# A change to a kernel

A Trainium2 kernel in raw Bass. Each change is traced through the code before it is run; then its result is given, and at the end why.

## The inputs

The reference program's inputs, by name, type and shape:

~~~text
L0_attn_x: float32 [4, 2048, 256]
L0_attn_c_attn_w: float32 [768, 256]
L0_attn_c_attn_b: float32 [768]
L0_attn_q2l_w: float32 [32, 16]
L0_attn_q2l_b: float32 [32]
L0_attn_kv2l_w: float32 [32, 16]
L0_attn_kv2l_b: float32 [32]
L0_attn_l2o_w: float32 [16, 32]
L0_attn_l2o_b: float32 [16]
L0_attn_wqk_w: float32 [32, 32]
L0_attn_wqk_b: float32 [32]
L0_attn_cproj_w: float32 [256, 256]
L0_attn_cproj_b: float32 [256]
L0_ffn_rw1: float32 [256, 1024]
L0_ffn_rb1: float32 [1024]
L0_ffn_rw2: float32 [1024, 8]
L0_ffn_rb2: float32 [8]
L0_ffn_ew1: float32 [8, 256, 1024]
L0_ffn_eb1: float32 [8, 1024]
L0_ffn_ew2: float32 [8, 1024, 256]
L0_ffn_eb2: float32 [8, 256]
~~~

## The kernel

This version passes the check below. Parts that the changes do not touch are left out, as marked.

~~~python
from contextlib import ExitStack
import numpy as np
import concourse.bass as bass
from concourse import mybir
F32 = mybir.dt.float32
F32R = mybir.dt.float32r
BF16 = mybir.dt.bfloat16
U32 = mybir.dt.uint32
ALU = mybir.AluOpType
ACT = mybir.ActivationFunctionType
AX = mybir.AxisListType
P = 128
B, T, C = 4, 2048, 256
N = B * T
H, HD, L = 16, 16, 32
HG = P // L
G = H // HG
CH = 512
NC = T // CH
TT = CH // P
KC = C // P
SLOTS = B * G
SCALE = float(L) ** -0.5
# ... lines 24 to 29 stand in the diff
        self.nc, self.ctx, self.stage = nc, ctx, stage
    def sb(self, name, shape, dt=F32):
        return self.ctx.enter_context(self.nc.sbuf_tensor(f"{self.stage}_{name}", shape, dt))
    def ps(self, name, shape, dt=F32):
        return self.ctx.enter_context(self.nc.psum_tensor(f"{self.stage}_{name}_bank", shape, dt))
    def sem(self, name):
        return self.ctx.enter_context(self.nc.semaphore(f"{self.stage}_{name}"))
def project_heads(nc, a, d):
    NU = NC * G
    LAG = 2
    OPS = 4
    with ExitStack() as ctx:
        s = Scope(nc, ctx, "proj")
        sb, ps, sem = s.sb, s.ps, s.sem
        cq = sb("cq", [64, G, C])
        ck = sb("ck", [64, G, C])
        wv = sb("wv", [P, KC, C])
# ... lines 47 to 70 left out
        turned = sb("turned", [P, 2, 3, CH])
# ... lines 72 to 77 left out
        v_tok = sb("v_tok", [P, 2, TT, H, L])
        lat = [[ps(f"lat{i}{x}", [P, CH]) for x in "qk"] for i in range(2)]
        fin_q = ps("fin_q", [P, CH])
        fin_k = ps("fin_k", [P, CH])
        v_ps = [ps(f"v{i}", [P, 2, C]) for i in range(2)]
        fold_in = sem("fold_in")
        consts_in = sem("consts_in")
# ... lines 85 to 106 left out
        for free in (q_done, k_full_done, *parts_out, *v_out):
            nc.sync.sem_inc(free, FREE)
        for free, buffers in ((fin_q_ready, OPS), (fin_k_ready, OPS), (parts_done, 2), (k_high_done, 2), (v_copied, 2)):
            nc.sync.sem_inc(free, buffers)
        block = ctx.enter_context(nc.Block())
        loads = [
# ... lines 113 to 122 left out
        def after(c, k):
            return c[0], c[1] + k
        def units(c, per, plus=0, bufs=1):
# ... lines 126 to 140 left out
        def _(pool):
            def load(chunk, buf):
                pool.dma_start(xt[:, buf], xt_src[chunk]).then_inc(xt_in[buf], 16)
            def low_x(c):
# ... lines 145 to 150 left out
                nc.gpsimd.tensor_tensor(x_low[:, buf], xt[:, buf], x_high[:, buf].bitcast(F32),
                                        ALU.subtract).then_inc(x_split, 1)
# ... lines 153 to 155 left out
            def step(c):
                if c[1] % G == 0 and has_chunk(c, 1):
                    low_x(after(c, G))
                for i in range(3):
                    pool.wait_ge(highs_done, units(c, 3, i + 1))
                    nc.gpsimd.tensor_tensor(op_low[:, c[1] % OPS, i], turned[:, c[1] % 2, i],
                                            op_high[:, c[1] % OPS, i].bitcast(F32), ALU.subtract).then_inc(lows_done, 1)
# ... lines 163 to 167 left out
        def _(sp):
            for dst, src in loads[:FOLD_LOADS]:
                sp.dma_start(dst, src).then_inc(fold_in, 16)
            for dst, src in loads[FOLD_LOADS:]:
                sp.dma_start(dst, src).then_inc(consts_in, 16)
# ... lines 173 to 177 left out
            with sp.Fori(0, B) as seq:
                slot = [sp.snap(seq * G + g) for g in range(G)]
                for r in range(NU):
                    chunk, g = divmod(r, G)
                    sp.wait_ge(parts_done, units((seq, r), 1, 1 + 2))
# ... lines 183 to 195 left out
        def _(pe):
# ... lines 197 to 211 left out
            def latents(c):
# ... lines 213 to 215 left out
                if c[1] >= 2:
                    pe.wait_ge(roped, units(c, 4, -4))
# ... lines 218 to 221 left out
            def finish(c):
                high, low = op_high[:, c[1] % OPS], op_low[:, c[1] % OPS]
                pe.wait_ge(lows_done, units(c, 3, 2))
                pe.wait_ge(q_done, units(c, 1, FREE))
                product(fin_q[:], [(w[:, i, :], x[:, i]) for i in range(2) for w, x in
                                   ((wqk_high, high), (wqk_high, low), (wqk_low, high))]).then_inc(fin_q_ready, 1)
                pe.wait_ge(lows_done, units(c, 3, 3))
                pe.wait_ge(k_full_done, units(c, 1, FREE))
                product(fin_k[:], [(rot_r[:], high[:, 2]), (rot_r[:], low[:, 2])]).then_inc(fin_k_ready, 1)
            def values(c):
                buf = c[1] // G % 2
                for pair in range(2):
                    pe.wait_ge(v_copied, chunks(c, 2, pair + 1))
                    for t in range(2):
                        at = slice((2 * pair + t) * P, (2 * pair + t + 1) * P)
# ... lines 237 to 250 left out
        def _(act):
            def high_x(c):
# ... lines 253 to 256 left out
                nc.scalar.activation(x_high[:, buf], xt[:, buf], ACT.Copy).then_inc(x_high_done, 1)
            def finish(c):
                par = c[1] % 2
                act.wait_ge(fin_q_ready, units(c, 1, 1 + OPS))
                act.wait_ge(parts_out[par], units(c, 16, FREE, bufs=2))
                act.wait_ge(parts_done, units(c, 1, 1))
                nc.scalar.activation(q_full[:, par], fin_q[:], ACT.Identity, bias=b_qk[:], scale=SCALE)
                nc.scalar.activation(parts[:, par, 0], fin_q[:], ACT.Identity, bias=b_qk[:],
                                     scale=SCALE).then_inc(q_done, 1)
                act.wait_ge(k_full_done, units(c, 1, 1 + FREE))
                nc.scalar.activation(parts[:, par, 2], k_full[:, par], ACT.Copy).then_inc(k_high_done, 1)
            def step(c):
                if c[1] % G == 0 and has_chunk(c, 1):
                    high_x(after(c, G))
                act.wait_ge(fin_k_ready, units(c, 1, 1))
                for i, roped_by in enumerate((1, 2, 4)):
                    act.wait_ge(roped, units(c, 4, roped_by))
                    nc.scalar.activation(op_high[:, c[1] % OPS, i], turned[:, c[1] % 2, i], ACT.Copy).then_inc(highs_done, 1)
                if c[1] >= LAG:
                    finish(after(c, -LAG))
            high_x((0, 0))
            act.wait_ge(consts_in, 16 * (len(loads) - FOLD_LOADS))
# ... lines 279 to 284 left out
        def _(dve):
# ... lines 286 to 288 left out
            nc.vector.memset(v_tok[:, :, :, :, HD:HD + 1], 1.0).then_inc(filled, 1)
# ... lines 290 to 295 left out
            for high, _, src in split:
                nc.vector.tensor_copy(high, src).then_inc(high_weights, 1)
            nc.vector.tensor_copy(rot_r[:], rot[:, 1]).then_inc(weights_ready, 1)
            for i, (high, low, src) in enumerate(split):
                dve.wait_ge(high_weights, i + 1)
                nc.vector.tensor_tensor(low, src, high.bitcast(F32), ALU.subtract).then_inc(weights_ready, 1)
            dve.wait_ge(consts_in, 16 * (len(loads) - FOLD_LOADS))
            nc.vector.tensor_scalar(b_q[:], fin_q[:, 0:G], b_small[:, 0:1], None, ALU.add).then_inc(weights_ready, 1)
            nc.vector.tensor_scalar(b_k[:], fin_q[:, G:2 * G], b_small[:, 1:2], None, ALU.add).then_inc(weights_ready, 1)
            dve.wait_ge(filled, 3)
            dve.wait_ge(weights_ready, WEIGHTS)
            def rope(c):
                g, par = c[1] % G, c[1] % 2
                at = slice(c[1] // G % NC * CH, (c[1] // G % NC + 1) * CH)
                outs = ((0, b_q, cos, turned[:, par, 0]), (0, b_q, sin, turned[:, par, 1]),
                        (1, b_k, cos, k_cos[:, c[1] % OPS]), (1, b_k, sin, turned[:, par, 2]))
                for i, (x, bias, table, dst) in enumerate(outs):
                    if i % 2 == 0:
                        dve.wait_ge(lat_ready, units(c, 2, x + 1))
                    if c[1] >= 2 and i != 2:
                        dve.wait_ge(lows_done, units(c, 3, -6 + (1, 2, None, 3)[i]))
                    nc.vector.scalar_tensor_tensor(dst, lat[par][x][:], bias[:, g:g + 1], table[:, at],
                                                   ALU.add, ALU.mult).then_inc(roped, 1)
            def finish(c):
                par = c[1] % 2
                dve.wait_ge(fin_k_ready, units(c, 1, 1 + OPS))
                dve.wait_ge(k_high_done, units(c, 1, 1))
                nc.vector.tensor_tensor(k_full[:, par], fin_k[:], k_cos[:, c[1] % OPS], ALU.add).then_inc(k_full_done, 1)
            def low_parts(c):
                par = c[1] % 2
                dve.wait_ge(q_done, units(c, 1, 1 + FREE))
                nc.vector.tensor_tensor(parts[:, par, 1], q_full[:, par], parts[:, par, 0].bitcast(F32), ALU.subtract)
                dve.wait_ge(k_high_done, units(c, 1, 1 + 2))
                nc.vector.tensor_tensor(parts[:, par, 3], k_full[:, par], parts[:, par, 2].bitcast(F32),
                                        ALU.subtract).then_inc(parts_done, 1)
            def values(c):
                buf = c[1] // G % 2
                for pair in range(2):
                    dve.wait_ge(v_ready, chunks(c, 2, pair + 1))
                    dve.wait_ge(v_out[buf], chunks(c, 16 * G, FREE, bufs=2))
                    for t in range(2):
                        last = nc.vector.tensor_tensor(
                            v_tok[:, buf, 2 * pair + t, :, 0:HD],
                            v_ps[pair][:, t, :].rearrange("p (h e) -> p h e", e=HD),
                            b_v[:].rearrange("p (h e) -> p h e", e=HD), ALU.add)
                    last.then_inc(v_copied, 1)
            def step(c):
                rope(c)
                if c[1] > LAG:
                    low_parts(after(c, -LAG - 1))
                if c[1] >= LAG:
                    finish(after(c, -LAG))
                if c[1] % G == G - 1:
                    values(c)
            run_units(dve, step)
            low_parts(after(LAST[0], -1))
            for c in LAST:
                finish(c)
                low_parts(c)
KS = [(p, c, kt) for p in range(2) for c in range(NC) for kt in range(TT * (c + 1))]
# ... lines 356 to 492 stand in the diff
                group, r = divmod(u, MUG)
                c, j, t, kb = MU[r]
                par = group % 2
# ... lines 496 to 606 stand in the diff
            nc.gpsimd.memset(k_st[3 * L:3 * L + 2].bitcast(F32), 1.0).then_inc(ones_set, 1)
            zero = pool.to_reg(0.0)
            with pool.Fori(0, ITS) as it:
                for k in range(NK):
                    p, c, kt = KS[k]
# ... lines 612 to 651 stand in the diff
                nc.vector.tensor_tensor(y[:, n % 2], turned[:, :, :, 0:HD],
# ... lines 653 to 679 stand in the diff
def mix_and_route(nc, a, d, keep_on_chip, early):
    NCH = B * NC
    ROUND = 4
    BODIES = (NCH - 1) // ROUND
    gather_idx, kept, top_vals = keep_on_chip
    with ExitStack() as ctx:
        s = Scope(nc, ctx, "mix")
        sb, ps, sem = s.sb, s.ps, s.sem
        l2o = sb("l2o", [P, 64])
        kv2l = sb("kv2l", [P, 64])
        kv2l_b = sb("kv2l_b", [P, 1])
        l2o_b = sb("l2o_b", [64, 1])
        cproj = sb("cproj", [64, G, C])
        cproj_b = sb("cproj_b", [P, C])
        rw1 = sb("rw1", [P, KC, HID])
        rw1_high = sb("rw1_high", [P, KC, HID], F32R)
        rw1_low = sb("rw1_low", [P, KC, HID], F32R)
        rb1 = sb("rb1", [P, MC])
        rw2 = sb("rw2", [P, MC, L])
        rb2 = sb("rb2", [P, TT, E])
        ident = sb("ident", [P, P])
        fold8 = sb("fold8", [P, E])
        before_f = sb("before_f", [P, P])
        before = sb("before", [P, P], BF16)
# ... lines 704 to 728 left out
        rest = sb("rest", [P, TT, E])
# ... lines 730 to 740 left out
        slot = sb("slot", [P, 2 * TT])
# ... lines 742 to 744 left out
        mix_ps = [ps(f"mix{i}", [P, 2, C]) for i in range(2)]
        xt_ps = [ps(f"xt{i}", [P, CH]) for i in range(2)]
        hid_ps = [ps(f"hid{i}", [P, CH]) for i in range(2)]
        l2_ps = ps("l2", [P, CH])
        small = ps("small", [P, 2, TT, E])
        fold_in = sem("fold_in")
        consts_in = sem("consts_in")
# ... lines 752 to 767 left out
        high_done = sem("high_done")
# ... lines 769 to 785 left out
        for free in (z_done, turned_copied, l2_copied, pos_read, *x1_out, hid_ready, logits_ready, x1_done,
                     hid_done, mixed, x1t_split):
            nc.sync.sem_inc(free, FREE)
        nc.sync.sem_inc(rows_free, ROUND)
        block = ctx.enter_context(nc.Block())
        loads = [
# ... lines 792 to 802 left out
        def after(c, k):
            return c[0], c[1] + k
        def count(c, per, plus=0, bufs=1):
            body, r = c
            return body * (ROUND // bufs * per) + (r // bufs * per + plus)
# ... lines 808 to 819 left out
        def _(sp):
# ... lines 821 to 827 left out
            for dst, src in loads[:FOLD_LOADS]:
                sp.dma_start(dst, src).then_inc(fold_in, 16)
            load(0, 0)
            for dst, src in loads[FOLD_LOADS:]:
                sp.dma_start(dst, src).then_inc(consts_in, 16)
# ... lines 833 to 841 left out
            def step(c):
# ... lines 843 to 851 left out
                if not is_first(c):
                    done = after(c, -1)
                    sp.wait_ge(scattered[done[1] % ROUND], count(done, 16 * 2 * TT, 16 * 2 * TT, bufs=ROUND))
                    sp.sem_inc(rows_free, 1)
# ... lines 856 to 859 left out
        def _(pool):
# ... lines 861 to 868 left out
            def bias(c):
# ... lines 870 to 873 left out
                nc.gpsimd.tensor_tensor(xb[:, sub], xr[:, sub], b_out[:].unsqueeze(1).broadcast_to([P, TT, C]),
                                        ALU.add).then_inc(biased, 1)
            def scatter(c):
                pool.wait_ge(slots_done, count(c, 1, 1))
                pool.sem_inc(scatter_due, 1)
# ... lines 879 to 896 left out
        def _(pe):
# ... lines 898 to 909 left out
            pe.wait_ge(consts_in, 16 * (len(loads) - FOLD_LOADS))
            def turn(source, wait_free, turned):
                for k in range(KC):
# ... lines 913 to 915 left out
                    last.then_inc(turned, 1)
# ... lines 917 to 988 left out
        def _(act):
            act.wait_ge(set_up, SET_UP)
            act.wait_ge(consts_in, 16 * (len(loads) - FOLD_LOADS))
            nc.scalar.activation(rw1_high[:], rw1[:], ACT.Copy).then_inc(rw1_split, 1)
# ... lines 993 to 996 left out
            def norm(c, tiles):
# ... lines 998 to 1001 left out
                for t in tiles:
                    nc.scalar.activation(x1[:, buf, t], z[:, sub, t], ACT.Identity, bias=shift[:, sub, t:t + 1],
                                         scale=rstd[:, sub, t:t + 1]).then_inc(x1_done, 1)
# ... lines 1005 to 1034 left out
        def _(dve):
# ... lines 1036 to 1141 left out
class ExpertOperands:
# ... lines 1143 to 1145 left out
        self.ident = s.sb("ident", [P, P])
# ... lines 1147 to 1153 left out
    def load_weights(self, sp, e, sub):
        for dst, src in ((self.w1[:, sub], self.a["ew1"][e].rearrange("(k p) n -> p k n", p=P)),
                         (self.w2[:, sub], self.a["ew2"][e].rearrange("(m p) n -> p m n", p=P))):
            sp.dma_start(dst, src).then_inc(self.w_in[sub], 16)
    def load_biases(self, sp, e, sub):
        for dst, src in ((self.b1[:, sub], self.a["eb1"][e]), (self.b2[:, sub], self.a["eb2"][e])):
            sp.dma_start(dst, src).then_inc(self.b_in[sub], 16)
    def load_first(self, sp):
        sp.dma_start(self.ident[:], self.a["ident"]).then_inc(self.ident_in, 16)
# ... lines 1163 to 1165 left out
def experts(nc, a, d, early):
    ITS = E // SUBS
    HALVES = SUBS * CAP // CH
    with ExitStack() as ctx:
        s = Scope(nc, ctx, "exp")
        sb, ps, sem = s.sb, s.ps, s.sem
        ident, w1, w2, b1, b2 = early.ident, early.w1, early.w2, early.b1, early.b2
# ... lines 1173 to 1188 left out
        turned = sem("turned")
# ... lines 1190 to 1199 left out
        for free in (turned_copied, eo_done, eo_ready, hid_ready, hid_done, *eo_out):
            nc.sync.sem_inc(free, FREE)
# ... lines 1202 to 1209 left out
        def _(sp):
# ... lines 1211 to 1214 left out
            def body(it, half, ahead, expert_ahead):
                for q in range(HALVES):
# ... lines 1217 to 1219 left out
                    if ahead is not None:
                        sp.wait_ge(turned, it * (KC * HALVES) + KC * (q + 1))
# ... lines 1222 to 1231 left out
            for i in range(2):
                sp.wait_ge(eo_out[i], 16 * ITS * HALVES // 2 + FREE)
        @block.tensor
        def _(pe):
            pe.wait_ge(ident_in, 16)
            def turn(it, q):
                pe.wait_ge(rows_in[q % HALVES], it * 16 + 16 * (q // HALVES + 1))
                for k in range(KC):
# ... lines 1240 to 1242 left out
                    last.then_inc(turned, 1)
# ... lines 1244 to 1278 left out
        def _(act):
            def high_weights(it, sub):
# ... lines 1281 to 1283 left out
                nc.scalar.activation(w1_high[:, sub], w1[:, sub], ACT.Copy).then_inc(weights_high, 1)
                nc.scalar.activation(w2_high[:, sub], w2[:, sub], ACT.Copy).then_inc(weights_high, 1)
            def rows_of(it, q):
                for k in range(KC):
                    act.wait_ge(turned, it * (KC * HALVES) + (KC * q + k + 1))
                    act.wait_ge(hid_ready, it * (MC * HALVES) + (max(MC * (q - 1), 0) + FREE))
                    nc.scalar.activation(rows_high[:, q % 2, k], xt_ps[k][:], ACT.Copy).then_inc(rows_high_done, 1)
# ... lines 1291 to 1308 left out
        def _(dve):
            def low_weights(it, sub):
                for i, (w, high, low) in enumerate(((w1, w1_high, w1_low), (w2, w2_high, w2_low))):
                    dve.wait_ge(weights_high, it * (2 * SUBS) + (2 * sub + i + 1))
                    nc.vector.tensor_tensor(low[:, sub % SUBS], w[:, sub % SUBS], high[:, sub % SUBS].bitcast(F32),
                                            ALU.subtract).then_inc(weights_split, 1)
            def rows_of(it, q):
                for k in range(KC):
                    dve.wait_ge(rows_high_done, it * (KC * HALVES) + (KC * q + k + 1))
                    nc.vector.tensor_tensor(rows_low[:, q % 2, k], xt_ps[k][:], rows_high[:, q % 2, k].bitcast(F32),
                                            ALU.subtract).then_inc(turned_copied, 1)
            def add_bias(it, q):
# ... lines 1321 to 1323 left out
                for i in range(2):
                    dve.wait_ge(eo_ready, it * (2 * HALVES) + (2 * q + i + 1 + FREE))
                    nc.vector.tensor_tensor(eo[:, q % 2, 2 * i:2 * i + 2], eo_ps[i][:],
                                            b2[:, q // 2].unsqueeze(1).broadcast_to([P, 2, C]), ALU.add).then_inc(eo_done, 1)
            def body(it, last):
                for q in range(HALVES):
                    for m in range(MC):
                        dve.wait_ge(hid_high_done, it * (MC * HALVES) + (MC * q + m + 1))
                        nc.vector.tensor_tensor(hid_low[:, m], hid[:, m % 2], hid_high[:, m].bitcast(F32),
                                                ALU.subtract).then_inc(hid_done, 1)
# ... lines 1334 to 1341 left out
def combine(nc, a, d, keep_on_chip, out):
    NCH = B * NC
    ITS = NCH // SUBS
    gather_idx, kept, top_vals = keep_on_chip
    with ExitStack() as ctx:
        s = Scope(nc, ctx, "fin")
        sb, sem = s.sb, s.sem
# ... lines 1349 to 1382 left out
        for free in (*stored, result_done):
            nc.sync.sem_inc(free, FREE)
# ... lines 1385 to 1387 left out
        def _(pool):
            pool.memset(eps[:], EPS).then_inc(set_up, 1)
            for ci in range(NCH):
                if ci >= SUBS:
                    pool.wait_ge(z_done, TT * (ci - 1))
                for kt in range(2 * TT):
                    pool.indirect_dma_start(
                        eo[:, ci % SUBS, kt, :], None, d["eo"],
                        bass.IndirectOffsetOnAxis(ap=gather_idx[:, ci, kt:kt + 1], axis=0),
                    ).then_inc(gathered[ci % SUBS], 16)
        @block.sync
        def _(sp):
            def load(ci, sub):
                sp.dma_start(x1[:, sub].rearrange("p t c -> p (t c)"), d["x1"][ci]).then_inc(x1_in[sub], 16)
            def body(it, ci, ahead):
                for sub in range(SUBS):
                    if ahead is not None:
# ... lines 1405 to 1410 left out
            with sp.Fori(0, ITS - 1) as it:
                body(it, [sp.snap(it * SUBS + i) for i in range(SUBS)], [sp.snap(it * SUBS + (SUBS + i)) for i in range(SUBS)])
            body(ITS - 1, [(ITS - 1) * SUBS + i for i in range(SUBS)], None)
            for i in range(SUBS):
                sp.wait_ge(stored[i], 16 * ITS + FREE)
        @block.scalar
        def _(act):
# ... lines 1418 to 1420 left out
            with act.Fori(0, ITS) as it:
                for sub in range(SUBS):
# ... lines 1423 to 1426 left out
                    for t in range(TT):
                        nc.scalar.activation(result[:, sub, t], z[:, sub, t], ACT.Identity, bias=shift[:, sub, t:t + 1],
                                             scale=rstd[:, sub, t:t + 1]).then_inc(result_done, 1)
        @block.vector
        def _(dve):
            first, second = top_vals[:, :, 0:TT], top_vals[:, :, TT:2 * TT]
            nc.vector.tensor_tensor(gap[:], second, first, ALU.subtract).then_inc(gap_done, 1)
            dve.wait_ge(ratio_done, 1)
            nc.vector.tensor_scalar(total[:], ratio[:], 1.0, None, ALU.add).then_inc(weights, 1)
# ... lines 1436 to 1443 left out
            with dve.Fori(0, ITS) as it:
                for sub in range(SUBS):
# ... lines 1446 to 1450 left out
                    for t in range(TT):
                        nc.vector.scalar_tensor_tensor(half_z[:, sub, t], eo[:, sub, t], w_here[:, sub, t:t + 1], x1[:, sub, t],
                                                       ALU.mult, ALU.add).then_inc(half_done, 1)
                    for t in range(TT):
                        dve.wait_ge(half_done, it * (SUBS * TT) + (TT * sub + t + 1))
                        nc.vector.scalar_tensor_tensor(z[:, sub, t], eo[:, sub, TT + t], w_here[:, sub, TT + t:TT + t + 1],
                                                       half_z[:, sub, t], ALU.mult, ALU.add).then_inc(z_done, 1)
# ... lines 1458 to 1460 left out
                    for t in range(TT):
                        dve.wait_ge(stats_done, it * (SUBS * TT) + (TT * sub + t + 1))
                        dve.sem_inc(aggr_due, 1)
                        nc.vector.bn_aggr(moments[:, sub, t], stats[:, sub, t]).then_inc(moments_done, 1)
                    dve.wait_ge(std_done, it * SUBS + (sub + 1))
                    nc.vector.reciprocal(rstd[:, sub], std[:, sub]).then_inc(rstd_done, 1)
                    dve.wait_ge(rstd_done, it * SUBS + (sub + 1))
                    nc.vector.scalar_tensor_tensor(shift[:, sub], moments[:, sub, :, 0], -1.0, rstd[:, sub],
                                                   ALU.mult, ALU.mult).then_inc(norm_ready, 1)
def const_arrays():
    f = np.float32
    inv = (f(1.0) / np.power(f(10000.0), np.arange(0, L, 2, dtype=f) / f(L))).astype(f)
    angle = np.outer(np.arange(T, dtype=f), inv).astype(f)
    cos = np.tile(np.repeat(np.cos(angle), 2, axis=1).T, (HG, 1)).astype(f)
    sin = np.tile(np.repeat(np.sin(angle), 2, axis=1).T, (HG, 1)).astype(f)
    rot = np.zeros((2, P, P), f)
    even = np.arange(0, P, 2)
    rot[0, even, even + 1], rot[0, even + 1, even] = -1.0, 1.0
    rot[1, even + 1, even], rot[1, even, even + 1] = -1.0, 1.0
    row = np.arange(P)
    return {
        "cos": cos, "sin": sin, "rot": rot, "ident": np.eye(P, dtype=f),
# ... lines 1483 to 1489 stand in the diff
        out = np.zeros((m.shape[0] * n, m.shape[1] * n), dtype)
        for i in range(n):
            out[i * m.shape[0]:(i + 1) * m.shape[0], i * m.shape[1]:(i + 1) * m.shape[1]] = m
        return out
    bias = w["L0_attn_c_attn_b"]
    return {
        "x_t": w["L0_attn_x"].reshape(N, C).T,
        "c_attn_w": w["L0_attn_c_attn_w"],
        "wv_t": w["L0_attn_c_attn_w"][2 * C:].T,
        "fold_q": blocks(w["L0_attn_q2l_w"].T, HG),
        "fold_k": blocks(w["L0_attn_kv2l_w"].T, HG),
        "b_cq": bias[0:C].reshape(G, HG * HD).T,
        "b_ck": bias[C:2 * C].reshape(G, HG * HD).T,
        "b_v": np.tile(bias[2 * C:], (P, 1)),
        "b_small": np.stack([np.tile(w[f"L0_attn_{n}_b"], HG) for n in ("q2l", "kv2l", "wqk")], axis=1),
        "wqk_t": blocks(w["L0_attn_wqk_w"].T, HG),
        "x": w["L0_attn_x"].reshape(N, C),
        "l2o": blocks(w["L0_attn_l2o_w"].T, HG),
        "kv2l": blocks(w["L0_attn_kv2l_w"], HG),
        "kv2l_b": np.tile(w["L0_attn_kv2l_b"], HG)[:, None],
        "l2o_b": np.tile(w["L0_attn_l2o_b"], HG)[:, None],
        "cproj_t": w["L0_attn_cproj_w"].T,
        "cproj_b": np.tile(w["L0_attn_cproj_b"], (P, 1)),
        "rw1": w["L0_ffn_rw1"], "rw2": w["L0_ffn_rw2"],
        "rb1": w["L0_ffn_rb1"].reshape(MC, P).T,
        "rb2": np.tile(w["L0_ffn_rb2"], (P, TT, 1)),
        "ew1": w["L0_ffn_ew1"], "ew2": w["L0_ffn_ew2"],
        "eb1": w["L0_ffn_eb1"].reshape(E, MC, P).transpose(0, 2, 1),
        "eb2": np.tile(w["L0_ffn_eb2"][:, None, :], (1, P, 1)),
    }
def program(nc, a, out):
    def scratch(name, shape, dt=F32):
        return nc.dram_tensor(name, shape, dt, kind="Internal").ap()
    d = {
        "qk": scratch("qk_parts", (SLOTS + 1, NC, 4, P, CH)),
        "v": scratch("v_tokens", (SLOTS + 1, NC, P, TT, HG * L)),
# ... lines 1526 to 1543 left out
def kernel(**inputs):
# ... lines 1545 to 1547 left out
    arrays = {**laid_out({k: np.asarray(v) for k, v in inputs.items()}), **const_arrays()}
    arrays = {f"in_{n}": np.ascontiguousarray(v) for n, v in arrays.items()}
# ... lines 1550 to 1555 left out
~~~

## The check

Each version is built for the chip and then run in the instruction-level simulator with its race detector on. The run must end, and the outputs must be finite and agree with the reference within bounds. A version can fail by a data race, a semaphore race, a deadlock, NaN or inf, wrong values, a read of memory that it has not written, or a refusal by the build. The simulator fills memory that was never written with NaN and refuses most reads of bytes that still belong to an earlier tile. The race detector takes semaphore waits and drains, with what follows from them, as order. Queue order serves between TensorE's matmuls and transposes, except in the row-tile case below; on another engine it does not order a compute instruction's write after an earlier compute instruction's read, whatever the distance. It also counts as data races, when nothing orders them, two engines on one PSUM bank and 32-partition quadrant, reads included; two matmuls from different row tiles of one tiling mode into one bank and quadrant; and two Pool instructions in which different Q7 cores both read or both write the same 16 partitions, the cores being counted from each operand's start partition. A wait on an engine's compute instruction covers its earlier compute instructions. Most reads of SBUF or PSUM bytes last written under another tensor's name are refused, padding included.

## Change 1, to the kernel above

~~~diff
--- before.py
+++ after.py
@@ -24,6 +24,7 @@
 E, CAP, HID = 8, 1024, 1024
 MC = HID // P
 NEG = -1.0e30
+LEAST = -3.0e38
 FREE = 1
 class Scope:
     def __init__(self, nc, ctx, stage):
@@ -356,137 +357,129 @@
 KSG = len(KS) // 2
 MU = [(c, j, t, kb) for c in range(NC) for j in range(HG) for t in range(TT) for kb in range(c + 1)]
 MUG = len(MU)
-PER_STEP = MUG // KSG
 LEAD = 5 * HG * TT
 CHUNK_END = [TT * (c + 1) * (c + 2) // 2 for c in range(NC)]
 MU_END = [HG * TT * (c + 1) * (c + 2) // 2 for c in range(NC)]
-def maxima_ending(k):
-    done = LEAD + PER_STEP * (k + 1)
-    group, rest = divmod(done, MUG)
+PAIR = 2
+AHEAD = 3
+TURN_AFTER = 5
+def maxima_through(units):
+    group, rest = divmod(units, MUG)
     if rest == 0:
         return NC * group - 1
     return NC * group + MU_END.index(rest) if rest in MU_END else None
 def attend(nc, a, d):
     ITS = SLOTS // 2
     NK = len(KS)
+    NS = HG * NK
+    BURST = PAIR * HG
+    ROWS = 2 * HG * TT
+    PUT = 16 * P // L
     with ExitStack() as ctx:
         s = Scope(nc, ctx, "att")
         sb, ps, sem = s.sb, s.ps, s.sem
         q_st = sb("q_st", [98, NC, HG, CH], F32R)
         k_st = sb("k_st", [98, 2, NC, HG, CH], F32R)
         v_st = sb("v_st", [P, 2, NC, TT, HG * L])
-        probs = sb("probs", [P, 4, HG, CH])
-        mask_f = sb("mask_f", [P, P])
-        mask = sb("mask", [P, P], BF16)
-        ident_b = sb("ident_b", [P, P], BF16)
+        probs = sb("probs", [P, 2 * PAIR, HG, CH])
+        edge = sb("edge", [P, CH])
+        edge_sum = sb("edge_sum", [P, 4, CH])
         ident = sb("ident", [P, P])
         partial_max = sb("partial_max", [P, 2, HG * TT, NC])
         neg_max = sb("neg_max", [P, 2, HG * TT])
-        max_high = sb("max_high", [HG * TT, 2, P], F32R)
-        max_low = sb("max_low", [HG * TT, 2, P], F32R)
+        max_parts = sb("max_parts", [P, 2, ROWS], F32R)
+        max_rows = sb("max_rows", [P, 2, ROWS])
         y_raw = sb("y_raw", [P, 2, CH])
         recip = sb("recip", [P, TT, HG])
         y = sb("y", [P, 2, TT, HG, HD])
         score_ps = [ps(f"score{i}", [P, CH]) for i in range(3)]
         max_ps = [ps(f"max{i}", [P, CH]) for i in range(3)]
-        acc = ps("acc", [P, CH])
-        misc = ps("misc", [P, CH])
+        acc = [ps(f"acc{i}", [P, CH]) for i in range(2)]
         consts_in = sem("consts_in")
-        mask_set = sem("mask_set")
+        edge_set = sem("edge_set")
         ones_set = sem("ones_set")
         loaded = [sem(f"loaded{c}") for c in range(NC)]
         unit_scored = sem("unit_scored")
         unit_reduced = sem("unit_reduced")
         max_combined = sem("max_combined")
-        misc_ready = sem("misc_ready")
         max_split = sem("max_split")
-        high_done = sem("high_done")
+        rows_ready = sem("rows_ready")
         shift_in = [sem(f"shift_in{i}") for i in range(2)]
         scored = sem("scored")
         exped = sem("exped")
         masked = sem("masked")
         edge_due = sem("edge_due")
+        masked_max_due = sem("masked_max_due")
         weighted = sem("weighted")
         acc_read = sem("acc_read")
+        sums_turned = sem("sums_turned")
         recip_done = sem("recip_done")
         y_done = sem("y_done")
         y_out = [sem(f"y_out{i}") for i in range(2)]
-        for free in (y_done, max_split, *y_out):
+        nc.sync.sem_inc(y_done, 2)
+        for free in y_out:
             nc.sync.sem_inc(free, FREE)
         block = ctx.enter_context(nc.Block())
-        loads = [(mask_f[:], a["mask"]), (ident[:], a["ident"])]
         qk_src = d["qk"].rearrange("s c f (j p) n -> s c f p j n", p=L)
-        MISC_BODY = 2 * NC * 2
-        MISC_HEAD = 2
-        def misc_uses():
-            out = []
-            for k in range(NK):
-                if k and maxima_ending(k - 1) is not None:
-                    out.append(("max", maxima_ending(k - 1)))
-                n = sums_at(k)
-                if n is not None:
-                    out.append(("sum", n))
-            if maxima_ending(NK - 1) is not None:
-                out.append(("max", maxima_ending(NK - 1)))
-            out.append(("sum", 2 * NC - 1))
-            return out
-        def sums_at(k):
-            p, r = divmod(k - 2, KSG)
-            if r == 0:
-                return NC - 1 if p == 1 else None
-            return NC * p + CHUNK_END.index(r) if r in CHUNK_END[:-1] else None
-        def max_bank(u):
-            return (u - LEAD) % 3
-        uses = misc_uses()
-        assert len(uses) == MISC_BODY, uses
-        def first_of_chunk(k):
-            return KS[k][2] == 0
         def chunk_step(k):
             return NC * KS[k][0] + KS[k][1]
         def last_step(n):
             return (n // NC) * KSG + CHUNK_END[n % NC]
+        def burst_slot(k):
+            return min(BURST * (k // PAIR + 2) - AHEAD, NS - AHEAD) - 1
+        def chunk_weighed_at(slot):
+            ends = [n for n in range(2 * NC) if burst_slot(last_step(n) - 1) == slot]
+            return ends[0] if ends else None
+        def sums_due_at(slot):
+            ends = [n for n in range(2 * NC - 1) if burst_slot(last_step(n) - 1) + TURN_AFTER == slot]
+            return ends[0] if ends else None
+        def maxima_at(slot):
+            return maxima_through(LEAD + slot + 1) if 0 <= slot < NS else None
         def load(sp, slot, par, c):
             for dst, f in ((q_st[0:L, c], 0), (q_st[L:2 * L, c], 0), (q_st[2 * L:3 * L, c], 1),
                            (k_st[0:L, par, c], 2), (k_st[L:2 * L, par, c], 3), (k_st[2 * L:3 * L, par, c], 2)):
                 sp.dma_start(dst.bitcast(F32), qk_src[slot, c, f]).then_inc(loaded[c], 16)
             sp.dma_start(v_st[:, par, c], d["v"][slot, c]).then_inc(loaded[c], 16)
         def put_shift(sp, m):
-            for row, src in ((3 * L, max_high), (3 * L + 1, max_low)):
-                sp.dma_start(q_st[row:row + 1, m % NC].rearrange("p j (t n) -> p (j t) n", n=P).bitcast(F32),
-                             src[:, m % 2].bitcast(F32)).then_inc(shift_in[m % 2], 16)
+            for at in range(0, P, L):
+                sp.dma_start(q_st[3 * L:3 * L + 2, m % NC].rearrange("w j (t n) -> w (j t) n", n=P)[:, :, at:at + L].bitcast(F32),
+                             max_rows[at:at + L, m % 2]).then_inc(shift_in[m % 2], 16)
         @block.sync
         def _(sp):
-            for dst, src in loads:
-                sp.dma_start(dst, src).then_inc(consts_in, 16)
+            sp.dma_start(edge[:], a["edge"]).then_inc(consts_in, 16)
+            sp.dma_start(ident[:], a["ident"]).then_inc(consts_in, 16)
             for c in range(NC):
                 load(sp, 0, 0, c)
             for m in range(2):
-                sp.wait_ge(max_split, m + 1 + FREE)
+                sp.wait_ge(rows_ready, m + 1)
                 put_shift(sp, m)
             with sp.Fori(0, B) as b, sp.Fori(0, G // 2) as gp:
                 it = sp.snap(b * (G // 2) + gp)
                 slot = [sp.snap(it * 2 + p) for p in range(3)]
                 cols = [sp.snap(gp * (2 * HG * HD) + p * (HG * HD)) for p in range(2)]
-                for k in range(NK + 1):
-                    n = chunk_step(k - 1) if k else None
-                    if k and (k == NK or first_of_chunk(k)):
-                        sp.wait_ge(weighted, it * NK + k)
+                def store_y(n):
+                    sp.wait_ge(y_done, it * (2 * NC) + (n + 1 + 2))
+                    sp.dma_start(d["y"][b, n % NC, :, :, bass.ds(cols[n // NC], HG * HD)],
+                                 y[:, n % 2].rearrange("p t j e -> p t (j e)")).then_inc(y_out[n % 2], 16)
+                for i in range(NS):
+                    n = chunk_weighed_at(i)
+                    if n is not None:
+                        sp.wait_ge(weighted, it * NK + last_step(n))
                         load(sp, slot[n // NC + 1], (n // NC + 1) % 2, n % NC)
-                    m = maxima_ending(k - 1) if k else None
+                    m = maxima_at(i - 4)
                     if m is not None:
-                        sp.wait_ge(max_split, it * (2 * NC) + (m + 1 + FREE))
+                        sp.wait_ge(rows_ready, it * (2 * NC) + (m + 1))
                         put_shift(sp, m)
-                    n = 2 * NC - 1 if k == NK else sums_at(k)
+                    n = sums_due_at(i - 1)
                     if n is not None:
-                        sp.wait_ge(y_done, it * (2 * NC) + (n + 1 + FREE))
-                        sp.dma_start(d["y"][b, n % NC, :, :, bass.ds(cols[n // NC], HG * HD)],
-                                     y[:, n % 2].rearrange("p t j e -> p t (j e)")).then_inc(y_out[n % 2], 16)
+                        store_y(n)
+                store_y(2 * NC - 1)
             for i in range(2):
                 sp.wait_ge(y_out[i], 16 * ITS * NC + FREE)
             for c in range(NC):
                 sp.wait_ge(loaded[c], 112 * (SLOTS + 1))
             for i in range(2):
-                sp.wait_ge(shift_in[i], 32 * (ITS * NC + 1))
+                sp.wait_ge(shift_in[i], PUT * (ITS * NC + 1))
         @block.tensor
         def _(pe):
             def max_unit(base, u, wait_free=True):
@@ -496,111 +489,85 @@
                 if r == 0 or MU[r - 1][0] != c:
                     pe.wait_ge(loaded[c], base * (2 * 112) + 112 * (group + 1))
                 if wait_free:
-                    pe.wait_ge(unit_reduced, base * (2 * MUG) + (u - 1 if (u - LEAD) % (2 * MUG) < 2 else u - 2))
+                    pe.wait_ge(unit_reduced, base * NS + (u - 1 if (u - LEAD) % NS < 2 else u - 2))
                 width = CH if kb < c else (t + 1) * P
-                out = max_ps[max_bank(u)]
-                last = nc.tensor.matmul(out[:, 0:width], q_st[0:3 * L, c, j, t * P:(t + 1) * P],
-                                        k_st[0:3 * L, par, kb, j, 0:width], start=True, stop=(kb < c))
-                if kb == c:
-                    last = nc.tensor.matmul(out[:, width - P:width], ident_b[:], mask[:], start=False, stop=True)
-                last.then_inc(unit_scored, 1)
-            def misc_free(it, use):
-                before = [what for what, _ in uses[:max(use - MISC_HEAD, 0)]]
-                if use:
-                    pe.wait_ge(max_split, it * (2 * NC) + ((min(use, MISC_HEAD) + before.count("max")) + FREE))
-                if use >= MISC_HEAD:
-                    pe.wait_ge(y_done, it * (2 * NC) + (before.count("sum") + FREE))
-            def transpose_max(it, m, use):
-                pe.wait_ge(max_combined, it * (2 * NC) + (m + 1))
-                misc_free(it, use)
-                nc.tensor.transpose(misc[0:HG * TT, 0:P], neg_max[:, m % 2], ident[:]).then_inc(misc_ready, 1)
-            def turn_sums(it, n, use):
+                nc.tensor.matmul(max_ps[(u - LEAD) % NS % 3][:, 0:width], q_st[0:3 * L, c, j, t * P:(t + 1) * P],
+                                 k_st[0:3 * L, par, kb, j, 0:width], start=True, stop=True).then_inc(unit_scored, 1)
+            def turn_sums(it, n):
                 pe.wait_ge(acc_read, it * (2 * NC) + (n + 1))
-                misc_free(it, use)
                 for t in range(TT):
-                    last = nc.tensor.transpose(misc[:, t * P:(t + 1) * P], y_raw[:, n % 2, t * P:(t + 1) * P], ident[:])
-                last.then_inc(misc_ready, 1)
+                    last = nc.tensor.transpose(acc[n % 2][:, t * P:(t + 1) * P], y_raw[:, n % 2, t * P:(t + 1) * P], ident[:])
+                last.then_inc(sums_turned, 1)
             def exps_through(h):
-                return exps_next + (h - HG * NK)
-            def score(it, k, j):
+                return exps_next + (h - NS)
+            def score(it, h):
+                k, j = divmod(h, HG)
                 p, c, kt = KS[k % NK]
                 n = NC * p + c + 2 * NC * (k // NK)
-                h = HG * k + j
                 if kt == 0 and j == 0:
-                    pe.wait_ge(shift_in[n % 2], it * (32 * NC) + 32 * (n // 2 + 1))
+                    pe.wait_ge(shift_in[n % 2], it * (PUT * NC) + PUT * (n // 2 + 1))
                 if h >= 3:
-                    pe.wait_ge(exped, exps_through(h - 1 if k == NK and j < 2 else h - 2))
+                    pe.wait_ge(exped, exps_through(h - 1 if h - NS in (0, 1) else h - 2))
                 q0 = max(kt - TT * c, 0) * P
-                nc.tensor.matmul(score_ps[h % (HG * NK) % 3][:, q0:CH],
+                nc.tensor.matmul(score_ps[h % NS % 3][:, q0:CH],
                                  k_st[:, p, kt // TT, j, (kt % TT) * P:(kt % TT + 1) * P],
                                  q_st[:, c, j, q0:CH], start=True, stop=True).then_inc(scored, 1)
             def weigh(it, k):
                 p, c, kt = KS[k]
-                diag = kt >= TT * c
+                n = NC * p + c
                 pe.wait_ge(exped, exps_through(HG * (k + 1)))
-                if diag:
-                    before = (NC * p + c) * TT + (kt - TT * c)
-                    pe.wait_ge(masked, it * (2 * NC * TT) + (before + 1))
-                if kt == 0 and k:
-                    pe.wait_ge(acc_read, it * (2 * NC) + (NC * p + c))
+                if kt >= TT * c:
+                    pe.wait_ge(masked, it * (2 * NC * TT) + (n * TT + (kt - TT * c) + 1))
+                if kt == 0:
+                    pe.wait_ge(y_done, it * (2 * NC) + (n - 1 + 2))
                 q0 = max(kt - TT * c, 0) * P
                 for j in range(HG):
-                    last = nc.tensor.matmul(acc[j * L:(j + 1) * L, q0:CH], v_st[:, p, kt // TT, kt % TT, j * L:(j + 1) * L],
-                                            probs[:, k % 4, j, q0:CH], start=(kt == 0), stop=(kt == TT * (c + 1) - 1),
-                                            skip_group_check=True)
+                    last = nc.tensor.matmul(acc[n % 2][j * L:(j + 1) * L, q0:CH],
+                                            v_st[:, p, kt // TT, kt % TT, j * L:(j + 1) * L],
+                                            probs[:, k % (2 * PAIR), j, q0:CH], start=(kt == 0),
+                                            stop=(kt == TT * (c + 1) - 1), skip_group_check=True)
                 last.then_inc(weighted, 1)
-            pe.wait_ge(consts_in, 16 * len(loads))
-            pe.wait_ge(mask_set, 2)
+            pe.wait_ge(consts_in, 32)
             for u in range(LEAD):
                 max_unit(0, u, wait_free=(u >= 2))
-                if u + 1 in MU_END:
-                    m = MU_END.index(u + 1)
-                    transpose_max(0, m, m)
             pe.wait_ge(ones_set, 1)
-            for j in range(HG - 1):
-                score(0, 0, j)
+            for h in range(AHEAD):
+                score(0, h)
             with pe.Fori(0, ITS) as it:
-                use = 0
-                exps_next = pe.snap((it + 1) * (HG * NK))
-                score(it, 0, HG - 1)
-                for k in range(NK):
-                    for j in range(HG):
-                        if k < NK - 1 or j < HG - 1:
-                            score(it, k + 1, j)
-                        if k < NK - 1:
-                            max_unit(it, LEAD + PER_STEP * k + j)
-                    if k and maxima_ending(k - 1) is not None:
-                        transpose_max(it, maxima_ending(k - 1), MISC_HEAD + use)
-                        use += 1
-                    weigh(it, k)
-                    if k == NK - 1:
-                        for j in range(HG):
-                            max_unit(it, LEAD + PER_STEP * k + j)
-                    if sums_at(k) is not None:
-                        turn_sums(it, sums_at(k), MISC_HEAD + use)
-                        use += 1
-                if maxima_ending(NK - 1) is not None:
-                    transpose_max(it, maxima_ending(NK - 1), MISC_HEAD + use)
-                    use += 1
-                turn_sums(it, 2 * NC - 1, MISC_HEAD + use)
+                exps_next = pe.snap((it + 1) * NS)
+                for i in range(NS):
+                    score(it, AHEAD + i)
+                    max_unit(it, LEAD + i)
+                    done = (AHEAD + i + 1) // BURST - 1
+                    if (AHEAD + i + 1) % BURST == 0 and done and AHEAD + i < NS:
+                        for k in range(PAIR * (done - 1), PAIR * done):
+                            weigh(it, k)
+                        if done == NK // PAIR - 1:
+                            for k in range(PAIR * done, PAIR * (done + 1)):
+                                weigh(it, k)
+                    n = sums_due_at(i)
+                    if n is not None:
+                        turn_sums(it, n)
+                turn_sums(it, 2 * NC - 1)
         @block.scalar
         def _(act):
             def read_acc(it, n):
                 act.wait_ge(weighted, it * NK + last_step(n))
-                act.wait_ge(y_done, it * (2 * NC) + (max(n - 1, 0) + FREE))
-                nc.scalar.activation(y_raw[:, n % 2], acc[:], ACT.Copy).then_inc(acc_read, 1)
+                act.wait_ge(y_done, it * (2 * NC) + (n - 1 + 2))
+                nc.scalar.activation(y_raw[:, n % 2], acc[n % 2][:], ACT.Copy).then_inc(acc_read, 1)
             with act.Fori(0, ITS) as it:
                 for k in range(NK):
                     p, c, kt = KS[k]
                     q0 = max(kt - TT * c, 0) * P
-                    if k >= 4:
-                        act.wait_ge(weighted, it * NK + (k - 3))
+                    if k >= 2 * PAIR:
+                        act.wait_ge(weighted, it * NK + (k - 2 * PAIR + 1))
                     for j in range(HG):
-                        act.wait_ge(scored, it * (HG * NK) + (HG * k + j + 1))
-                        nc.scalar.activation(probs[:, k % 4, j, q0:CH], score_ps[(HG * k + j) % 3][:, q0:CH],
+                        act.wait_ge(scored, it * NS + (HG * k + j + 1))
+                        nc.scalar.activation(probs[:, k % (2 * PAIR), j, q0:CH], score_ps[(HG * k + j) % 3][:, q0:CH],
                                              ACT.Exp).then_inc(exped, 1)
-                    if k and first_of_chunk(k):
-                        read_acc(it, chunk_step(k) - 1)
+                    for n in range(2 * NC - 1):
+                        if k == last_step(n) - 1 + PAIR:
+                            read_acc(it, n)
                 read_acc(it, 2 * NC - 1)
         @block.gpsimd
         def _(pool):
@@ -612,40 +579,48 @@
                     if kt < TT * c:
                         continue
                     q0 = (kt - TT * c) * P
-                    pool.wait_ge(exped, it * (HG * NK) + HG * (k + 1))
+                    pool.wait_ge(exped, it * NS + HG * (k + 1))
                     pool.sem_inc(edge_due, 1)
-                    edge = probs[:, k % 4, :, q0:q0 + P]
-                    nc.gpsimd.affine_select(out=edge, in_=edge, pattern=[[0, HG], [1, P]], compare_op=ALU.is_ge,
+                    block_probs = probs[:, k % (2 * PAIR), :, q0:q0 + P]
+                    nc.gpsimd.affine_select(out=block_probs, in_=block_probs, pattern=[[0, HG], [1, P]], compare_op=ALU.is_ge,
                                             fill=zero, base=0, channel_multiplier=-1).then_inc(masked, 1)
         @block.vector
         def _(dve):
-            dve.wait_ge(consts_in, 16 * len(loads))
-            nc.vector.tensor_copy(mask[:], mask_f[:]).then_inc(mask_set, 1)
-            nc.vector.tensor_copy(ident_b[:], ident[:]).then_inc(mask_set, 1)
+            dve.wait_ge(consts_in, 32)
             def reduce_unit(base, u):
                 r = u % MUG
                 c, j, t, kb = MU[r]
                 m = NC * (u // MUG) + c
-                width = CH if kb < c else (t + 1) * P
-                dve.wait_ge(unit_scored, base * (2 * MUG) + (u + 1))
-                nc.vector.tensor_reduce(partial_max[:, m % 2, j * TT + t, kb:kb + 1], max_ps[max_bank(u)][:, 0:width],
-                                        AX.X, ALU.max).then_inc(unit_reduced, 1)
+                bank = max_ps[(u - LEAD) % NS % 3]
+                best = partial_max[:, m % 2, j * TT + t, kb:kb + 1]
+                dve.wait_ge(unit_scored, base * NS + (u + 1))
+                if kb < c:
+                    nc.vector.tensor_reduce(best, bank[:], AX.X, ALU.max).then_inc(unit_reduced, 1)
+                else:
+                    width = (t + 1) * P
+                    dve.sem_inc(masked_max_due, 1)
+                    nc.vector.tensor_tensor_reduce(
+                        out=edge_sum[:, u % 4, 0:width], in0=bank[:, 0:width], in1=edge[:, CH - width:CH], scale=1.0, scalar=LEAST,
+                        op0=ALU.add, op1=ALU.max, accum_out=best).then_inc(unit_reduced, 1)
             def combine_max(base, m, units):
-                dve.wait_ge(unit_reduced, base * (2 * MUG) + units)
-                if m >= 2:
-                    dve.wait_ge(max_split, base * (2 * NC) + (m - 1 + FREE))
+                dve.wait_ge(unit_reduced, base * NS + units)
                 nc.vector.tensor_reduce(neg_max[:, m % 2], partial_max[:, m % 2, :, 0:m % NC + 1],
                                         AX.X, ALU.max, negate=True).then_inc(max_combined, 1)
-            def split_max(base, m, use):
-                dve.wait_ge(misc_ready, base * MISC_BODY + (use + 1))
-                dve.wait_ge(shift_in[m % 2], base * (32 * NC) + 32 * (m // 2))
-                nc.vector.tensor_copy(max_high[:, m % 2], misc[0:HG * TT, 0:P]).then_inc(high_done, 1)
-                dve.wait_ge(high_done, base * (2 * NC) + (m + 1))
-                nc.vector.tensor_tensor(max_low[:, m % 2], misc[0:HG * TT, 0:P], max_high[:, m % 2].bitcast(F32),
-                                        ALU.subtract).then_inc(max_split, 1)
-            def divide(base, n, use):
-                dve.wait_ge(misc_ready, base * MISC_BODY + (use + 1))
-                turned = misc[:].rearrange("p (t j l) -> p t j l", t=TT, j=HG)
+            def high_max(base, m):
+                dve.wait_ge(max_combined, base * (2 * NC) + (m + 1))
+                nc.vector.tensor_copy(max_parts[:, m % 2, 0:HG * TT], neg_max[:, m % 2]).then_inc(max_split, 1)
+            def low_max(base, m):
+                dve.wait_ge(max_split, base * (4 * NC) + (2 * m + 1))
+                nc.vector.tensor_tensor(max_parts[:, m % 2, HG * TT:ROWS], neg_max[:, m % 2],
+                                        max_parts[:, m % 2, 0:HG * TT].bitcast(F32), ALU.subtract).then_inc(max_split, 1)
+            def turn_max(base, m):
+                dve.wait_ge(max_split, base * (4 * NC) + (2 * m + 2))
+                if m >= 2:
+                    dve.wait_ge(shift_in[m % 2], base * (PUT * NC) + PUT * (m // 2))
+                nc.vector.transpose(max_rows[:, m % 2], max_parts[:, m % 2].bitcast(F32)).then_inc(rows_ready, 1)
+            def divide(base, n):
+                dve.wait_ge(sums_turned, base * (2 * NC) + (n + 1))
+                turned = acc[n % 2][:].rearrange("p (t j l) -> p t j l", t=TT, j=HG)
                 nc.vector.reciprocal(recip[:], turned[:, :, :, HD]).then_inc(recip_done, 1)
                 dve.wait_ge(recip_done, base * (2 * NC) + (n + 1))
                 dve.wait_ge(y_out[n % 2], base * (16 * NC) + (16 * (n // 2) + FREE))
@@ -653,27 +628,26 @@
                                         recip[:].unsqueeze(3).broadcast_to([P, TT, HG, HD]), ALU.mult).then_inc(y_done, 1)
             for u in range(LEAD):
                 reduce_unit(0, u)
-                if u + 1 in MU_END:
-                    m = MU_END.index(u + 1)
+                m = maxima_through(u + 1)
+                if m is not None:
                     combine_max(0, m, u + 1)
-                    split_max(0, m, m)
+                    high_max(0, m)
+                    low_max(0, m)
+                    turn_max(0, m)
             with dve.Fori(0, ITS) as it:
-                use = 0
-                for k in range(NK):
-                    for i in range(PER_STEP):
-                        reduce_unit(it, LEAD + PER_STEP * k + i)
-                    if k and maxima_ending(k - 1) is not None:
-                        split_max(it, maxima_ending(k - 1), MISC_HEAD + use)
-                        use += 1
-                    if sums_at(k) is not None:
-                        divide(it, sums_at(k), MISC_HEAD + use)
-                        use += 1
-                    if maxima_ending(k) is not None:
-                        combine_max(it, maxima_ending(k), LEAD + PER_STEP * (k + 1))
-                if maxima_ending(NK - 1) is not None:
-                    split_max(it, maxima_ending(NK - 1), MISC_HEAD + use)
-                    use += 1
-                divide(it, 2 * NC - 1, MISC_HEAD + use)
+                for i in range(NS):
+                    reduce_unit(it, LEAD + i)
+                    for stage, after in ((high_max, 1), (low_max, 2), (turn_max, 3)):
+                        m = maxima_at(i - after)
+                        if m is not None:
+                            stage(it, m)
+                    m = maxima_at(i)
+                    if m is not None:
+                        combine_max(it, m, LEAD + i + 1)
+                    n = sums_due_at(i - 1)
+                    if n is not None:
+                        divide(it, n)
+                divide(it, 2 * NC - 1)
 EPS = 1e-5
 SUBS = 2
 DROPPED = 65536
@@ -1483,7 +1457,7 @@
         "rev": np.tile(E - np.arange(E, dtype=f), (P, 1)),
         "before": (row[:, None] < row[None, :]).astype(f),
         "fold8": ((row[:, None] % L) == np.arange(E)[None, :]).astype(f),
-        "mask": np.where(row[None, :] > row[:, None], NEG, 0.0).astype(f),
+        "edge": np.where(np.arange(CH)[None, :] - (CH - P) > row[:, None], NEG, 0.0).astype(f),
     }
 def laid_out(w):
     def blocks(m, n, dtype=np.float32):
~~~

### Trace

1. Hunks in the diff's order.
   - Constants: `LEAST`, `PAIR = 2`, `AHEAD = 3`, `TURN_AFTER = 5`; `PER_STEP` goes.
   - Buffers: `edge`, `edge_sum` (4 slots), `max_parts`, `max_rows` arrive; the mask, `ident_b`, `max_high`, `max_low` go. `misc` goes and `acc` becomes two banks.
   - Semaphores: `sums_turned`, `rows_ready`, `masked_max_due`, `edge_set` arrive; `y_done` starts at 2 and `max_split` at 0.
   - SP: a slot schedule over 320 slots; `put_shift` becomes four DMAs.
   - PE: no mask matmul, one max unit per score, weighing in bursts, sums turned into `acc[n % 2]`.
   - ACT and Pool: `read_acc` moved, probs index renamed.
   - DVE: `tensor_tensor_reduce` for edge units, a split of the maximum in three stages, and a DVE transpose.
   - Host: array `edge` replaces `mask`.

2. Numbers. NC=4, TT=4, HG=4, ITS=8, NK=80, MUG=160, NS=320, LEAD=80, BURST=8, ROWS=32, PUT=64. `MU_END` is 16, 48, 96, 160. `last_step` for n=0..7 is 4, 12, 24, 40, 44, 52, 64, 80. PSUM is 3+3+2 = 8 banks of 2 KiB, exactly full. SBUF for this stage is 165,568 bytes per partition, against about 208 KiB usable; growth is near 7.5 KiB. What `early` holds at this point is not printed, but the two weight buffers would add 32 KiB and still fit.

3. Do the max banks get reused safely? The bank is `(u - LEAD) % NS % 3`. Units 78, 79, 80, 81 use banks 0, 1, 0, 1. Unit 80 needs 79 reductions and waits for `u - 1` = 79; unit 81 waits for 80. Unit 82 (bank 2, last used by 77) waits for 80. Unit 83 waits for 81, covering unit 80. In the lead, unit 3 waits for 1. Closed by `if (u - LEAD) % NS < 2`.

4. `edge_sum[:, u % 4]` is written by DVE with nobody reading. Is write u ordered after write u-4? DVE waits `unit_scored` u+1, whose matmul waited for `unit_reduced` of at least u-2, which covers units through u-3. 400 and 80 agree mod 4, so the wrap is alike.

5. New DVE operands. `in0` is PSUM, `in1` SBUF, so only one tensor input comes from PSUM, as the Trainium skill's PSUM page demands. `best` is [128,1]. The slice `edge[:, CH-width:CH]` puts x-384 = key - 128t, so keys above the row get -1e30 and the rest 0: the causal mask of the removed matmul. Start value -3e38 lies under every score, so the max is exact. `edge` is loaded under its name and `consts_in` reaches 32 before use.

6. Split of the maximum. `combine_max` waits for its units. m=2..9 end at slots 15, 79, 95, 127, 175, 239, 255, 287; high, low and turn follow at +1, +2, +3. Counts: `max_combined` 8 per trip, `max_split` 16 per trip with 2m+1 and 2m+2, `rows_ready` 8. With m=0,1 in the lead these agree. Is `neg_max[m % 2]` overwritten while low_max(m-2) reads it? The old `max_split` wait is gone, but `turn_max(m-2)` waited on DVE for 2(m-2)+2, so low_max had finished. `max_parts` against turn_max(m-2): reduce units between them are waited by PE, and DVE waits PE's scores; a wait on a compute instruction covers earlier compute instructions of the engine.

7. Transpose layout. The Trainium skill's VectorE page says the DVE transpose works on independent 32×32 blocks. Input [128,32] becomes `max_rows[32b + r, cc] = max_parts[32b + cc, r]`, with r = w·16 + j·4 + t. The destination is [2,16,32] in order w, (j t), n at columns `at:at+32`; the source is [32,32] with row w·16+jt. Same order, 1024 elements each. j step 512 and t step 128 merge. The old DMA also matched [16,128] with [1,16,128], so ranks may differ; that is the same kind of regrouping.

8. `shift_in`. Each put gives 64; per trip four per parity, `PUT * NC` = 256. `turn_max` waits 64·(m//2): m=4 waits 128 (puts 0 and 2). On trip 1, m=2 waits 320, the count after puts 0,2,4,6,8. End 64·33 matches. Only one put per parity is in flight, so partial increments cannot be mistaken.
   Are the old shift rows still read? Put m comes at SP slots 19, 83, 99, 131, 179, 243, 259, 291. The weighted waits for n=m-4 are at 20, 52, 100, 164, 180, 212 for m=4..9, all earlier; m=2,3 follow the previous trip's 260 and 316. Closed.

9. Loads. SP loads at slots 20, 52, 100, 164, 180, 212, 260, 316. Max units first need them at slots 80, 96, 128, 176, 240, 256, 288 and next trip's 16, each later. k and v of parity p+1 are overwritten only after the previous slot of that parity was weighed. `loaded` ends at 112·17.

10. Score banks. h=320 reuses bank 0 from 318 and waits for 319 exps; h=321 reuses bank 1 from 319 and waits for 320; h=322 reuses bank 2 from 317 and waits for 320. In the middle `h - 2` covers h-3. `exps_through(h)` equals it·320+h.
    Shifts: score n starts at slots 45, 93, 157, 173, 205, 253, 317 for n=2..8; puts stand at SP 19, 83, 99, 131, 179, 243, 259. No cycle.

11. Weighing. Bursts run at i=12 (k=0,1), 20 (2,3), ..., 316 (76 to 79). ACT for step k needs weighted k-3. At i=28 PE waits for exp 28, step 7, needing 4, given at i=20. At i=32, step 8 needs 5 and 6 are given. At 316, exps through 319 need weighted 76, given at 308, and score 319 was issued at the same slot's start. No deadlock. Probs 0..3 of the next trip are written without a weighted wait; `read_acc(it, 7)` has waited for 80 on ACT.

12. `acc`. ACT reads n at k = 5, 13, 25, 41, 45, 53, 65; PE turns at 25, 57, 105, 169, 185, 217, 265, after the scores those exps need. Divides stand one slot later. Weigh with kt=0 waits `n - 1 + 2`, i.e. divides through n-2: n=2 at i=60 needs divide 0 (26), n=4 at 172 needs divide 2 (106), n=5 at 188 needs divide 3 (170, not required before divide 4), n=7 at 268 needs divide 5 (218). Correction: n=5 needs divide 3 itself, since n-2 = 3; it stands at 170, earlier than 188. For n=0 next trip divide 6 is needed, and it stands at 266. So the bank is never shared by two engines.

13. `recip` is single and the new waits cover only divide n-2. Could reciprocal n overwrite it while multiply n-1 reads? Divides lie at least 16 slots apart, including 7 to next 0 (slot 26). `reduce_unit` in between increments `unit_reduced`, a max unit waits for it, and DVE waits for `unit_scored`; this covers the multiply. `y_raw` is held by `y_done` through n-2, `y` by `y_out` at 64 per trip and parity.

14. Host side: `a["edge"]` follows the new key. Whether an omitted line still names `mask` cannot be seen. The signature of `tensor_tensor_reduce` is not confirmed by the Trainium skill.

15. Forecast. No count, bank or schedule failed. The riskiest new access is the sums turned into `acc[n % 2]` beside ACT's and DVE's reads of that bank; it is closed by `acc_read` before the turn and `pe.wait_ge(y_done, it * (2 * NC) + (n - 1 + 2))` before the next chunk. The remaining risk is a builder rule on the new DVE instructions. A pass is expected.

Verdict before the run: it passes the check (chance of passing: 85 in 100).

### Result

The version passed the check.

## Why change 1 passed

A near version failed with a data race:

~~~text
RaceCondition: Single-core race (core 0)
WRITE(att_edge_sum) without proper synchronization with prior op WRITE(att_edge_sum) which is DVE instruction #533, but this WRITE is only synchronized with DVE instructions through #532.
[cut]
~~~

From that version to this one:

~~~diff
--- before.py
+++ after.py
@@ -384,5 +384,5 @@
         probs = sb("probs", [P, 2 * PAIR, HG, CH])
         edge = sb("edge", [P, CH])
-        edge_sum = sb("edge_sum", [P, CH])
+        edge_sum = sb("edge_sum", [P, 4, CH])
         ident = sb("ident", [P, P])
         partial_max = sb("partial_max", [P, 2, HG * TT, NC])
@@ -601,5 +601,5 @@
                     dve.sem_inc(masked_max_due, 1)
                     nc.vector.tensor_tensor_reduce(
-                        out=edge_sum[:, 0:width], in0=bank[:, 0:width], in1=edge[:, CH - width:CH], scale=1.0, scalar=LEAST,
+                        out=edge_sum[:, u % 4, 0:width], in0=bank[:, 0:width], in1=edge[:, CH - width:CH], scale=1.0, scalar=LEAST,
                         op0=ALU.add, op1=ALU.max, accum_out=best).then_inc(unit_reduced, 1)
             def combine_max(base, m, units):
~~~

The change gives every diagonal maximum a written output on DVE, `edge_sum`, that nothing reads. Queue order on DVE does not order one write after an earlier one in the checker, so reuse of a slot needs a semaphore path.

The path runs through PE. `dve.wait_ge(unit_scored, base * NS + (u + 1))` waits for the matmul of unit u. Outside the two exceptions per trip, and from u = 2 on, that matmul waited for a `unit_reduced` count of u - 2, so units through u-3 are finished. `edge_sum[:, u % 4, 0:width]` is written again four units later at the earliest, and u-4 is inside that cover. The wrap keeps the spacing, because 320 is a multiple of 4.

With the single buffer of the near version, write u meets write u-1, which the path does not cover. The message says exactly this: a write of `att_edge_sum` after DVE instruction #533, synchronized only through #532. The pair is likely units 0 and 1, whose matmuls wait for no reduction. The two changed lines, the four-slot declaration and the `u % 4` index, remove it. The rule on order comes from the check and the message. Neither write is ever read, so for this buffer the fault would hardly alter a result; that is not run on a chip.

The trace in hindsight. Step 4 decided it: it asked about `edge_sum` reuse and recounted the cover through u-3 correctly. Step 15 then ranked the turned sums in `acc[n % 2]` as riskiest, while the near version broke at `edge_sum`.

One false phrase, in step 12: "n=5 needs divide 3 (170, not required before divide 4)". The wait is n - 1 + 2 = 6 over a start of 2, so four divides, 0 to 3, are required; the step corrects this itself.

Step 2's 32 KiB for `early` and step 14's doubt about another use of `mask` rested on left-out lines. The pass settles for the checker the doubts over `tensor_tensor_reduce`, the DMA shapes, the space and `mask`.

To carry over. When an instruction gains an output that is only a by-product, check write against write on its own engine: count how many of the latest earlier units the semaphore path through the other engine leaves uncovered, and require enough slots to reach past them, or a wait on the earlier write or an explicit drain.
